# A change to a kernel

A Trainium2 kernel in raw Bass. Each change is traced through the code before it is run; then its result is given, and at the end why.

## The inputs

From the reference program:

~~~python
kernel_name = 'mk_adaln_ffn_d2_seqx_r8_a4c9dd'
~~~

The reference program's inputs, by name, type and shape:

~~~text
x: float32 [128, 32, 512]
itok_B_78_3631: int32 [128]
itok_B_3_7: int32 [128]
L0_cond_log_dt: float32 [32]
L0_cond_C: float32 [32, 64, 2]
L0_cond_log_A_real: float32 [32, 64]
L0_cond_A_imag: float32 [32, 64]
L0_cond_D: float32 [32]
L0_ffn_base_w: float32 [512, 512]
L0_ffn_base_b: float32 [512]
L0_ffn_A: float32 [64, 512]
L0_ffn_B: float32 [16, 512, 64]
L0_ffn_router_w: float32 [16, 512]
L1_cond_weight: float32 [8, 512, 512]
L1_ffn_weight: float32 [512, 512]
L1_ffn_bias: float32 [512]
L1_ffn_centroids: float32 [64, 512]
L1_ffn_assignments: int32 [512]
~~~

## The kernel

This version passes the check below. Parts that the changes do not touch are left out, as marked.

~~~python
import math
from contextlib import ExitStack
import concourse.bass as bass
from concourse import mybir
P = 128
B, H, L = 128, 32, 512
LB = L // P
NM = 64
E, R = 16, 64
NP = E * R // P
AR = R + E
IDS = 8
C = 64
GH = 4
NG = H // GH
# ... lines 16 to 24 stand in the diff
FA, FB = 16, 32
KPITCH = L + P
SCALING = 0.5
# ... lines 28 to 34 stand in the diff
I32 = mybir.dt.int32
U32 = mybir.dt.uint32
ALU = mybir.AluOpType
ACT = mybir.ActivationFunctionType
AX = mybir.AxisListType.X
def build(nc, x, lengths, adapter_ids, log_dt, ssm_c, log_a_real, a_imag, ssm_d, base_w, base_b,
          lora_a, lora_b, router_w, cond_w, ffn_w, ffn_bias, centroids, assignments, out):
    ctx = ExitStack()
    def sem(name):
        return ctx.enter_context(nc.semaphore(name))
    def alloc(stack, name, shape, dt=F32):
        return stack.enter_context(nc.sbuf_tensor(name, shape, dt))
    k_dram = nc.dram_tensor("k_rev", (2, H, KPITCH), F32, kind="Internal").ap()
    x1_dram = nc.dram_tensor("x1_sorted", (B * H, L), F32, kind="Internal").ap()
    with ctx:
        ident = alloc(ctx, "ident", [P, P])
        tile_id = alloc(ctx, "tile_adapter", [1, NTD], I32)
        tile_src = alloc(ctx, "tile_of_part", [1, NTD], I32)
        sort_row = alloc(ctx, "sorted_row", [P, NG], U32)
        sort_now = alloc(ctx, "sorted_row_of_group", [P, 1], U32)
        slot_off = alloc(ctx, "slot_threshold_added", [P, NTD])
        slot_row = alloc(ctx, "slot_out_row", [P, NTD], U32)
        w_id = alloc(ctx, "cond_w", [P, LB, L])
        onehot = alloc(ctx, "centroids_then_assignments", [C, L])[:, :]
        cent_raw = onehot
# ... lines 60 to 153 left out
        slot_v = carve(TB * NTD).rearrange("p (q t) -> p q t", q=TB)
        match = carve(TB * NTD).rearrange("p (q t) -> p q t", q=TB)
        h_less = carve(1)
        pad_add = carve(1)
        row_f = carve(NTD)
        row_pad = carve(NTD)
        l0.close()
        l1 = ExitStack()
        mwc = alloc(l1, "merged_w_and_c", [P, IDS, LB, 2, 2, HALF], F32R)
        fold = ExitStack()
        w_sp = [alloc(fold, f"cond_w_{m}", [P, LB, L], F32R) for m in ("hi", "lo")]
        wf = [alloc(fold, f"ffn_wT_and_centroidsT_{n}", [P, LB, 2, HALF], F32R) for n in ("hi", "lo")]
# ... lines 166 to 191 stand in the diff
        def bank(name):
            return ctx.enter_context(nc.psum_tensor(name, [P, 512], F32))
        accp = [ctx.enter_context(nc.psum_tensor(f"acc{j}", [P, 2, 512], F32)) for j in range(GH // 2)]
        acc = [accp[i // 2][:, i % 2, :] for i in range(GH)]
# ... lines 196 to 202 stand in the diff
        s_db = sem("d_and_base_b_loaded")
        s_w0l = sem("base_w_loaded")
        s_arl = sem("a_router_loaded")
        s_bl = sem("lora_b_loaded")
# ... lines 207 to 211 left out
        s_dn = sem("dve_layer1_chain")
# ... lines 213 to 266 left out
        m_ps = sem("merged_in_psum")
        m_hi = sem("merged_hi")
        m_lo = sem("merged_lo")
        s_l1l = sem("ffn_bias_loaded")
        s_asg = sem("assignments_loaded")
        s_l1c = sem("layer1_consts")
        xd_ps = sem("dots_x1T_in_psum")
# ... lines 274 to 279 stand in the diff
        dt_exp = sem("dots_exp_ready")
        cnt_ps = sem("hit_counts_in_psum")
        cs_rdy = sem("cluster_sel_ready")
        rs_ps = sem("row_sel_in_psum")
        s_rl = [sem(f"rows_loaded_{n}") for n in range(RB)]
        xe_ps = sem("x1T_in_psum")
        xe_hi = sem("x1T_hi")
        xe_lo = sem("x1T_lo")
# ... lines 288 to 296 stand in the diff
                return bw[part][:, k, :]
            if k < NP + LB:
                return w0[part][:, k - NP, :]
            if k < NWT:
                return arw[part][:, :, :]
            if k < NWT + LB:
                return wf[part][:, k - NWT, :, 0:L // 2]
            return wf[part][:, :, :, L // 2:HALF]
        def weight_in_psum(k, cols):
            src = acc[k % GH][:, 0:cols]
            if k == NWT - 1:
                return src.rearrange("p (k c) -> p k c", k=LB)
            if k < NWT:
                return src
# ... lines 311 to 316 stand in the diff
                self.others = {}
            def after(self, ins, other=None):
                if other is not None:
                    self.others[other.name] = self.others.get(other.name, 0) + 1
                    ins.then_inc(other, 1)
                    self.eng.wait_ge(other, self.others[other.name])
                    return
                self.n += 1
                ins.then_inc(self.s, 1)
                self.eng.wait_ge(self.s, self.base + self.n)
        def load_x(sp, n, i, g):
            sp.dma_start(xg[n][:, i, :], x[:, bass.ds(GH * g + i, 1), :].rearrange("b h l -> b (h l)")
                         ).then_inc(s_x[n][i], 16)
        hankel = bass.AP(k_dram.tensor, 0, [[1, P], [H * KPITCH, 2], [KPITCH, H], [1, L]])
        def load_hankel(sp, g, i):
            src = hankel[:, :, bass.ds(GH * g + i, 1), :].rearrange("p s h l -> p s (h l)")
            sp.dma_start(sk[i][:, :, :].bitcast(F32), src).then_inc(s_sk[i], 16)
        @block.sync
        def _(sp):
            def twice(t):
                return bass.AP(t.tensor, 0, [[NM, H], [0, 2], [1, NM]])
# ... lines 338 to 340 left out
            sp.dma_start(dt_bc, bass.AP(log_dt.tensor, 0, [[0, P], [1, H]])).then_inc(s_par, 16)
            sp.dma_start(len_i, bass.AP(lengths.tensor, 0, [[0, P], [1, B]])).then_inc(s_len, 16)
# ... lines 343 to 345 left out
            sp.dma_start(w_id[:, :, :], base_w.rearrange("(a p) l -> p a l", p=P)).then_inc(s_w0l, 16)
# ... lines 347 to 352 left out
            sp.dma_start(b0_bc[:, :], bass.AP(base_b.tensor, 0, [[0, P], [1, L]])).then_inc(s_db, 16)
            sp.dma_start(ids_ri, bass.AP(adapter_ids.tensor, 0, [[0, P], [1, B]])).then_inc(s_ids, 16)
# ... lines 355 to 359 left out
            sp.dma_start(w_id[:, :, :], ffn_w.rearrange("(a p) o -> p a o", p=P)).then_inc(s_fwl, 16)
# ... lines 361 to 371 left out
            def load_block(e, k):
                cols = slice(P * k, P * k + P)
                src = cw[bass.ds(e, 1), :, :, cols].rearrange("e p a k -> p (e a) k")
                sp.dma_start(w_id[:, :, cols], src).then_inc(s_cwl[k], 16)
# ... lines 376 to 378 left out
            sp.dma_start(onehot.bitcast(I32), bass.AP(assignments.tensor, 0, [[0, C], [1, L]])).then_inc(s_asg, 16)
# ... lines 380 to 383 left out
            with sp.Fori(0, (NG - 2) // XB) as t:
# ... lines 385 to 391 left out
            with sp.Fori(0, IDS - 1) as e:
# ... lines 393 to 396 left out
                sp.wait_ge(x1_st[n], 16 * len(range(n, NG, XB)))
            sp.wait_ge(t_rdy, 5)
            x1_tiles = x1_dram.rearrange("(t p) l -> t p l", p=P)
            def load_rows(t, dst, s):
# ... lines 401 to 429 stand in the diff
            return t.rearrange("p (h o) -> p h o", o=1).broadcast_to([P, H, n])
        def row(t, n):
            return t.rearrange("p (o b) -> p o b", o=1).broadcast_to([P, H, n])
# ... lines 433 to 439 stand in the diff
            chain.after(g.affine_select(out=ident[:, :], in_=ident[:, :], compare_op=ALU.not_equal, fill=1.0, base=0,
                            pattern=[[-1, P]], channel_multiplier=1), s_id)
            chain.after(g.memset(d_add, 0.0))
# ... lines 443 to 456 left out
            chain.after(g.iota(slot_v, [[1, TB], [TB, NTD]], base=0, channel_multiplier=0, **imprecise), s_sort)
# ... lines 458 to 472 left out
            for a in range(4):
                g.tensor_copy(w_rev[:, a, :].rearrange("p (k q) -> p k q", q=P),
                              w_id[:, a, :].rearrange("p (k q) -> p k q", q=P)[:, :, ::-1]).then_inc(s_rev, 1)
# ... lines 476 to 489 left out
            def x_bias(h, n, i):
                pool.wait_ge(u_ps, h + 1)
                g.tensor_tensor(xg[n][:, i, :], xg[n][:, i, :], b0_bc[:, :], ALU.add).then_inc(xb_rdy, 1)
# ... lines 493 to 497 left out
            last_row = pool.to_reg(B * H - 1)
# ... lines 499 to 503 left out
            def sorted_rows(gr):
                g.tensor_copy(sort_now[:, :], sort_row[:, bass.ds(gr, 1)]).then_inc(sn_rdy, 1)
            def scatter(gr, n, last):
# ... lines 507 to 510 left out
                g.indirect_dma_start(x1_groups, bass.IndirectOffsetOnAxis(ap=sort_now[:, 0:1], axis=0),
                                     xg[n][:, :, :].rearrange("p i l -> p (i l)"), None, bounds_check=last_group,
                                     oob_is_err=False).then_inc(x1_st[n], 16)
            def group(gr, n, stores):
                first, last = isinstance(gr, int) and gr == 0, isinstance(gr, int) and gr == NG - 1
                nxt = GH * gr + GH
                if not first:
                    scatter(gr - 1, (n - 1) % XB, False)
                if not last:
                    y_low(nxt, 0)
                g_low(gr, 0)
                g_low(gr, 1)
                for i in range(1, GH):
                    if not last:
                        y_low(nxt + i, i)
                    g_low(gr, i + 1)
                    if i == 1 and not first:
                        pool.wait_ge(x1_st[(n - 1) % XB], 16 * stores)
                        sorted_rows(gr)
                for i in range(GH - 1):
                    if not last:
                        x_bias(nxt + i, (n + 1) % XB, i)
                    g_low(gr, i + 5)
                if first:
# ... lines 535 to 537 left out
            with pool.Fori(0, (NG - 2) // XB) as t:
# ... lines 539 to 542 left out
            pool.wait_ge(t_rdy, 5)
            pool.wait_ge(m_ps, LB * IDS)
            g.memset(hitmax[:, :, :], 0.0).then_inc(s_l1c, 1)
# ... lines 546 to 574 stand in the diff
            act.wait_ge(s_par, 64)
            a.activation(S["dt"], dt_bc, ACT.Exp).then_inc(s_dt, 1)
            act.wait_ge(s_parT, 1)
            a.activation(S["ear"], par[:, 0, :], ACT.Exp).then_inc(s_dt, 1)
            act.wait_ge(s_t0, 1)
            a.activation(S["ea"], S["nal"], ACT.Exp, scale=-1.0).then_inc(s_mags, 1)
            a.activation(S["tnh"], S["nal"], ACT.Tanh, scale=-0.5).then_inc(s_mags, 1)
            act.wait_ge(s_mag, 2)
            a.activation(v_mag, v_mag, ACT.Exp, scale=-1.0).then_inc(s_mags, 1)
            a.activation(a_mag, a_mag, ACT.Exp, scale=-float(FB)).then_inc(s_mags, 1)
            act.wait_ge(s_t0, 2)
            a.activation(S["sn"], S["t0"], ACT.Sin, scale=TURN).then_inc(s_sin, 1)
            a.activation(S["sh"], S["t0"], ACT.Sin, scale=TURN / 2).then_inc(s_sin, 1)
            act.wait_ge(s_fr, 1)
            a.activation(a_ph, a_ph, ACT.Sin, scale=TURN).then_inc(s_sin, 1)
            act.wait_ge(s_fr, 2)
            a.activation(v_ph, v_ph, ACT.Sin, scale=TURN).then_inc(s_sin, 1)
            for k in range(NWT):
                act.wait_ge(s_wps, k + 1)
                cols = LB * AR if k == NWT - 1 else L
                a.activation(weight_out(k, 0), weight_in_psum(k, cols), ACT.Copy).then_inc(s_whi, 1)
            def layer1_weight_high(k):
# ... lines 597 to 599 left out
                a.activation(weight_out(NWT + k, 0), weight_in_psum(NWT + k, L if k < LB else LB * C), ACT.Copy
                             ).then_inc(s_whi, 1)
            def split_high(e, k):
# ... lines 603 to 605 left out
                else:
                    act.wait_ge(m_ps, LB * e + k - 3)
                a.activation(w_sp[0][:, :, P * k:P * k + P], w_id[:, :, P * k:P * k + P], ACT.Copy).then_inc(cw_hi, 1)
            def u_high(h, i, first=False):
# ... lines 610 to 612 left out
                a.activation(uT[i % 2][0][:, :, :], wb[0][:, :], ACT.Copy).then_inc(u_hi, 1)
            def y_high(h, i, first=False):
# ... lines 615 to 617 left out
                a.activation(yT[0][:, :, i, :], y32[i % 2][:, :, :], ACT.Copy).then_inc(y_hi, 1)
            def ar_evac(gr):
                act.wait_ge(ar_ps, gr + 1)
                a.activation(lgT[:, :], wb[0][R:AR, :], ACT.Copy).then_inc(ar_ev, 1)
                a.activation(res[0:R, :], wb[0][0:R, :], ACT.Copy).then_inc(ar_ev, 1)
            def g_high(gr, j):
# ... lines 624 to 626 left out
                a.activation(gT[j % 2][0][:, :], g32[j % 2][:, :], ACT.Copy).then_inc(g_hi, 1)
# ... lines 628 to 635 left out
            def group(gr, last):
                nxt = GH * gr + GH
# ... lines 638 to 641 left out
                a.activation(rex[:, :, :], rex[:, :, :], ACT.Exp).then_inc(r_exp, 1)
                if not last:
                    u_high(nxt, 0)
                    y_high(nxt, 0)
                    u_high(nxt + 1, 1)
                act.wait_ge(ct_ps, gr + 1)
                a.activation(cTs[:, :], bb[1][0:2 * E, :], ACT.Copy).then_inc(ct_sb, 1)
                g_high(gr, 0)
                g_high(gr, 1)
                for i in range(1, GH):
                    if not last:
                        y_high(nxt + i, i)
                        if i + 1 < GH:
                            u_high(nxt + i + 1, i + 1)
# ... lines 656 to 660 left out
            with act.Fori(0, NG - 1) as gr:
                group(gr, False)
            group(NG - 1, True)
            def x_high(t, n, ps, hi):
                act.wait_ge(ps, t + 1)
# ... lines 666 to 672 stand in the diff
                             accp[k % 2][:, :, 0:HALF], ACT.Copy).then_inc(m_hi, 1)
            for n in range(XB):
                act.wait_ge(x1_st[n], 16 * len(range(n, NG, XB)))
            with act.Fori(0, IDS - 1) as e:
                for k in range(LB):
                    merged_high(e, k)
# ... lines 679 to 712 stand in the diff
                for half in range(2):
                    v.tensor_copy(modes[:, 2 + q, NM * half:NM * half + NM], c_raw[:, :, q]).then_inc(s_stk, 1)
            dve.wait_ge(s_len, 16)
            chain.after(v.tensor_copy(len_f, len_i))
            dve.wait_ge(s_cst, 6)
            for k in range(LB):
                chain.after(v.tensor_scalar(mask[:, k, :], len_f, pos[:, k:k + 1], None, ALU.is_gt))
            dve.wait_ge(s_parP, 1)
            v.tensor_copy(par, bb[0][:, 0:4 * H].rearrange("p (q h) -> p q h", q=4)).then_inc(s_parT, 1)
            dve.wait_ge(s_parT, 1)
            dve.wait_ge(s_dt, 2)
            def tt(o, x0, x1, op):
                chain.after(v.tensor_tensor(S.get(o, o) if isinstance(o, str) else o,
                                            S[x0] if isinstance(x0, str) else x0,
                                            S[x1] if isinstance(x1, str) else x1, op))
            def ts(o, x0, s0, s1, op0, op1):
                chain.after(v.tensor_scalar(S[o] if isinstance(o, str) else o,
                                            S[x0] if isinstance(x0, str) else x0, s0, s1, op0, op1))
# ... lines 731 to 735 left out
            ts("tr", "tu", MAGIC, MAGIC, ALU.add, ALU.subtract)
# ... lines 737 to 775 left out
            for half, (f1, s1, f2, s2) in enumerate((("cr", 2.0, "ci", -2.0), ("ci", -2.0, "cr", -2.0))):
                rows = slice(NM * half, NM * half + NM)
# ... lines 778 to 785 left out
            v.tensor_tensor(a_ph[:, 0, :, :], a_ph[:, 0, :, :], a_ph[:, 1, :, :], ALU.add).then_inc(s_uv, 1)
# ... lines 787 to 802 left out
            def before(t, of):
# ... lines 804 to 836 left out
            def sort_places():
# ... lines 838 to 845 left out
                v.tensor_scalar(sort_row[:, :], g_iota, place[:, 5:6], None, ALU.add).then_inc(t_rdy, 1)
# ... lines 847 to 854 left out
            def sort_tables():
                dve.wait_ge(t_tab, 1)
                slot1 = wb[1][:, 0:NTD]
                v.tensor_scalar(slot_off[:, :], slot1, 0.5, 1e30, ALU.is_lt, ALU.mult).then_inc(t_rdy, 1)
                chain.after(v.tensor_scalar(row_f, slot1, float(H), h_less, ALU.mult, ALU.add))
                chain.after(v.tensor_scalar(row_pad, slot1, 0.5, pad_add, ALU.is_lt, ALU.mult))
                v.tensor_tensor(slot_row[:, :], row_f, row_pad, ALU.add).then_inc(t_rdy, 1)
                v.tensor_copy(tile_id[:, :], wb[1][0:1, 64:64 + NTD]).then_inc(t_rdy, 1)
                v.tensor_copy(tile_src[:, :], wb[1][0:1, 128:128 + NTD]).then_inc(t_rdy, 1)
# ... lines 864 to 873 left out
            def gated(gr, j):
# ... lines 875 to 877 left out
                v.tensor_tensor(g32[j % 2][:, :], bb[j % 2][:, :], res[:, :], ALU.mult).then_inc(g_mul, 1)
            def routing(gr):
                ch = Chain(dve, s_rt, ROUTE * gr)
# ... lines 881 to 925 left out
            def group(gr, n, last, first=False):
                nxt = GH * gr + GH
# ... lines 928 to 939 left out
                for i in range(1, GH):
                    if not last:
                        y_mask(nxt + i, i)
                        if i + 1 < GH:
                            u_low(nxt + i + 1, i + 1)
                    gated(gr, i + 1)
                    if first:
                        (sort_one_hot, sort_starts, sort_parts)[i - 1]()
                for j in range(GH + 1, NP):
                    gated(gr, j)
                    if first and j > GH + 1:
                        (sort_places, sort_slots)[j - GH - 2]()
                for i in range(GH):
                    dve.wait_ge(a_done, GH * gr + i + 1)
                    dve.wait_ge(xb_rdy, GH * gr + i + 1)
                    v.tensor_tensor(xg[n][:, i, :], acc[i][:, :], xg[n][:, i, :], ALU.add).then_inc(x1_rdy, 1)
                if first:
                    sort_tables()
            group(0, 0, False, True)
            with dve.Fori(0, (NG - 2) // XB) as t:
# ... lines 960 to 962 left out
            def x_low(t, n, hi, lo):
                dve.wait_ge(hi, t + 1)
                v.tensor_tensor(xts[n][1][:, :, :], wb[n][:, :].rearrange("p (k b) -> p k b", k=LB),
# ... lines 966 to 998 stand in the diff
                                accp[k % 2][:, :, 0:HALF],
                                mwc[:, bass.ds(e, 1), k, 0, :, :].rearrange("p e h c -> p (e h) c").bitcast(F32),
                                ALU.subtract).then_inc(m_lo, 1)
            with dve.Fori(0, IDS - 1) as e:
# ... lines 1003 to 1007 left out
            dve.wait_ge(s_l1c, 3)
            dve.wait_ge(t_rdy, 5)
            dve.wait_ge(s_asg, 16)
# ... lines 1011 to 1059 stand in the diff
            pe.wait_ge(s_id, 1)
            pe.wait_ge(s_stk, 4)
            for q in range(4):
                last = nc.tensor.transpose(bb[0][:, H * q:H * q + H], modes[:, q, :], ident[0:H, 0:H])
            last.then_inc(s_parP, 1)
            def weight(k):
                if k >= GH:
                    pe.wait_ge(s_wlo, k - GH + 1)
                bank = acc[k % GH]
# ... lines 1069 to 1071 left out
                elif k < NP + LB:
# ... lines 1073 to 1075 left out
                elif k < NWT:
                    pe.wait_ge(s_rev, 5)
                    src = [(ar_rev[:, P * a:P * a + P], AR * a) for a in range(LB)]
                elif k < NWT + LB:
                    a0 = k - NWT
                    pe.wait_ge(s_fwl, 32)
                    src = [(w_id[:, a, P * a0:P * a0 + P], P * a) for a in range(4)]
                else:
                    src = [(cent_raw[:, P * a:P * a + P], C * a) for a in range(LB)]
                for s, at in src:
                    rows, cols = s.shape[0], s.shape[1]
# ... lines 1087 to 1104 left out
            def y_conv(h, i, loads):
                pe.wait_ge(u_lo, h + 1)
                pe.wait_ge(s_sk[i], 16 * loads)
# ... lines 1108 to 1114 left out
            def ar_project(gr):
                pe.wait_ge(y_lo, GH * gr + GH)
                steps = [(a, b, k) for a, b in ((0, 0), (1, 0), (0, 1)) for k in range(LB)]
# ... lines 1118 to 1136 left out
            def gates(gr, j):
                if j >= 2:
                    pe.wait_ge(g_mul, NP * gr + j - 1)
                mm(bb[j % 2][:, :], sel[:, j, :], cTs[:, :], start=True, stop=True).then_inc(bc_ps, 1)
# ... lines 1141 to 1175 left out
            def group(gr, n, last, loads, first=False):
                nxt, n2 = GH * gr + GH, (n + 1) % XB
# ... lines 1178 to 1193 left out
                for i in range(1, GH):
                    if not last:
                        pe.wait_ge(y_ms, nxt + i)
# ... lines 1197 to 1211 left out
            with pe.Fori(0, (NG - 2) // XB) as t:
# ... lines 1213 to 1215 left out
            def transpose_rows(src, bank):
                for k in range(LB):
                    last = nc.tensor.transpose(wb[bank][:, P * k:P * k + P], src[:, P * k:P * k + P], ident[:, :])
                return last
            def merge(e, k):
                pe.wait_ge(cw_lo, LB * e + k + 1)
                if isinstance(e, int) and e == 0 and k < 2:
                    pe.wait_ge(x1_rdy, GH * NG + 2 * k + 2)
                else:
                    pe.wait_ge(m_lo, LB * e + k - 1)
                steps = [(a, b, o) for a, b in ((0, 0), (0, 1), (1, 0)) for o in range(LB)]
                for s in steps:
                    a, b, o = s
                    for h in range(2):
                        m = mm(accp[k % 2][:, h, 0:HALF], w_sp[a][:, o, P * k:P * k + P], wf[b][:, o, h, :],
                               start=s == steps[0], stop=s == steps[-1])
                m.then_inc(m_ps, 1)
            for k in range(LB):
                merge(0, k)
# ... lines 1235 to 1316 stand in the diff
_OUTS = [((B, H, L), "float32")]
def kernel(**inputs):
    import numpy as _np
    import concourse.bacc as _bacc
# ... lines 1321 to 1324 left out
    for name in _INS:
        a = _np.ascontiguousarray(inputs[name])
        arrays[f"in_{name}_dram"] = a
        args.append(nc.dram_tensor(f"in_{name}_dram", a.shape, _mybir.dt.from_np(a.dtype), kind="ExternalInput").ap())
    for i, (shape, dtype) in enumerate(_OUTS):
        dt = _mybir.dt.from_np(_np.dtype(dtype))
        args.append(nc.dram_tensor(f"out_{i}_dram", shape, dt, kind="ExternalOutput").ap())
# ... lines 1332 to 1335 left out
~~~

## The check

Each version is built for the chip and then run in the instruction-level simulator with its race detector on. The run must end, and the outputs must be finite and agree with the reference within bounds. A version can fail by a data race, a semaphore race, a deadlock, NaN or inf, wrong values, a read of memory that it has not written, or a refusal by the build. The simulator fills memory that was never written with NaN and refuses most reads of bytes that still belong to an earlier tile. The race detector takes semaphore waits and drains, with what follows from them, as order. Queue order serves between TensorE's matmuls and transposes, except in the row-tile case below; on another engine it does not order a compute instruction's write after an earlier compute instruction's read, whatever the distance. It also counts as data races, when nothing orders them, two engines on one PSUM bank and 32-partition quadrant, reads included; two matmuls from different row tiles of one tiling mode into one bank and quadrant; and two Pool instructions in which different Q7 cores both read or both write the same 16 partitions, the cores being counted from each operand's start partition. A wait on an engine's compute instruction covers its earlier compute instructions. Most reads of SBUF or PSUM bytes last written under another tensor's name are refused, padding included.

## Change 1, to the kernel above

~~~diff
--- before.py
+++ after.py
@@ -16,9 +16,20 @@
 XB = 3
 TB = 4
 NT = B // TB + IDS - 1
-TD = 5
-TK = 3
-NTD = TD * IDS
+TD = 8
+TS = 5
+NTD = TD * TS
+TURNS = [(2, 4, 7), (2, 5), (2, 4, 7), (2, 5), (2, 5)]
+KEEP = [len(turns) for turns in TURNS]
+ORDER = [TD * st + (TURNS[st].index(w) if w in TURNS[st] else w + sum(v > w for v in TURNS[st]))
+         for st in range(TS) for w in range(TD)]
+HOLD = [t for t in ORDER if t % TD < KEEP[t // TD]]
+NH = len(HOLD)
+LATER = [t for t in range(NT) if t not in HOLD]
+NL = len(LATER)
+ENDS = [e for i in range(NL) for e in [(True, i)] + ([(False, i // 2)] if i % 2 and i // 2 < NH else [])]
+NB = 15
+PARTS = {0: (0,), 1: (1,), 2: (2,), 3: (3, 4)}
 RB = 6
 WIDE = 2 * (L // 2 + C // 2)
 HALF = WIDE // 2
@@ -28,7 +39,6 @@
 MAGIC = 1.5 * 2.0 ** 23
 TURN = 6.283185
 ROUTE = 24
-DOTS = 6
 NWT = LB + 1 + NP
 F32 = mybir.dt.float32
 F32R = mybir.dt.float32r
@@ -166,26 +176,21 @@
         xts = [[alloc(fold, f"x1T_{m}_{n}", [P, LB, P], F32R) for m in ("hi", "lo")] for n in range(2)]
         rows2 = [alloc(fold, f"dots_rows_{n}", [P, L]) for n in range(2)]
         dots = alloc(fold, "dots", [P, TD, C])
-        dexp = alloc(fold, "dots_exp", [P, TD, C])
-        hits = alloc(fold, "hits", [P, TD, C])
         hitmax = alloc(fold, "hit_any_of_step", [P, TD, C])
         dmax = alloc(fold, "dots_max", [P, TD])
         dsum = alloc(fold, "dots_sum", [P, TD])
         dthr = alloc(fold, "dots_threshold", [P, TD])
         query = alloc(fold, "query_sel", [P, NTD])
+        hitany = alloc(fold, "hit_any", [P, C])
+        ones = alloc(fold, "ones", [P, P])
+        csel = alloc(fold, "cluster_sel", [C, P])
+        cidx = alloc(fold, "cluster_index", [C, 1])
         fold.close()
-        rows = [t[:, :] for t in rows2] + [w_id[:, n, :] for n in range(LB)]
-        outt = [alloc(l1, f"out_tile_{n}", [P, L])[:, :] for n in range(RB)]
-        dense = [alloc(l1, f"dense_{n}", [P, L]) for n in range(2)]
-        dsel = [alloc(l1, f"dense_sel_{n}", [P, L]) for n in range(RB)]
+        x1_rows = [t[:, :] for t in rows2] + [w_id[:, n, :] for n in range(LB)]
+        kept = [alloc(l1, f"dense_tile_{n}", [P, L])[:, :] for n in range(NB)]
         rowsel = alloc(l1, "row_sel", [P, L])
         b1_bc = alloc(l1, "ffn_bias_bc", [P, L])
-        row_now = [alloc(l1, f"out_row_of_tile_{n}", [P, 1], U32) for n in range(RB)]
-        hitany = alloc(l1, "hit_any", [P, C])
-        ones = alloc(l1, "ones", [P, P])
-        csel = alloc(l1, "cluster_sel", [C, P])
-        cidx = alloc(l1, "cluster_index", [C, 1])
-        assert (2 * RB + 2 + 2) * L + 8 * RB + C + 2 * P + 8 <= 4 * LB * L + 2 * LB * WIDE
+        assert (NB + 2) * L <= 4 * LB * L + 2 * LB * WIDE // 2 * 2
         l1.close()
         k_split = [yT[n][0:FA, :, :, :].rearrange("a k i b -> a (k i b)")[:, 0:H * FB]
                    .rearrange("a (h b) -> a h b", h=H) for n in range(2)]
@@ -196,7 +201,11 @@
         wb = [bank(f"work{i}") for i in range(2)]
         bb = [bank(f"bcast{i}") for i in range(2)]
         db = acc[2:] + acc[:2] + [t[:, :] for t in bb]
-        dotb = [[t[:, :] for t in bb], acc[:2]]
+        free, home = list(range(NH, NB)), {}
+        for later, i in ENDS:
+            home[later, i] = free.pop(0) if later else i
+            free.append(home[later, i])
+        uses = [[e for e in ENDS if home[e] == n] for n in range(NB)]
         s_par = sem("params_loaded")
         s_ids = sem("ids_loaded")
         s_len = sem("lengths_loaded")
@@ -274,6 +283,8 @@
         xd_hi = sem("dots_x1T_hi")
         xd_lo = sem("dots_x1T_lo")
         dm_ps = sem("dots_in_psum")
+        dk_ev = sem("keep_tile_copied")
+        kp_ev = sem("kept_tile_evacuated")
         dt_half = sem("dots_halves_copied")
         dt_ev = sem("dots_evacuated")
         dt_sh = sem("dots_shifted_ready")
@@ -288,9 +299,10 @@
         ft_ps = sem("dense_in_psum")
         ft_ev = sem("dense_evacuated")
         ft_sel = sem("dense_selected")
+        kp_sel = sem("kept_tile_selected")
         o_rdy = sem("out_tile_ready")
-        row_rdy = sem("out_rows_of_tile_ready")
-        s_out = [sem(f"out_stored_{n}") for n in range(RB)]
+        ok_rdy = sem("out_of_kept_tile_ready")
+        s_out = [sem(f"out_stored_{n}") for n in range(NB)]
         block = ctx.enter_context(nc.Block())
         def weight_out(k, part):
             if k < NP:
@@ -311,6 +323,10 @@
             if k < NWT + LB:
                 return src.rearrange("p (h c) -> p h c", h=2)
             return src.rearrange("p (k h c) -> p k h c", k=LB, h=2)
+        def row_load(g):
+            return 16 * (g // RB + 1)
+        def end_of(later, i):
+            return ENDS.index((later, i))
         class Chain:
             def __init__(self, eng, s, base=0):
                 self.eng, self.s, self.base, self.n = eng, s, base, 0
@@ -401,29 +417,24 @@
                 src = sp.value_load(tile_src[0:1, bass.ds(t, 1)], min_val=0, max_val=B // TB - 1)
                 sp.dma_start(dst, x1_tiles[bass.ds(src, 1), :, :].rearrange("t p l -> (t p) l")
                              ).then_inc(s, 16)
-            for w in range(TD):
-                if w == 2:
+            for g in range(NTD):
+                if g == 2:
                     sp.wait_ge(cw_lo, LB * IDS)
-                load_rows(w, rows[w], s_rl[w])
-            with sp.Fori(1, IDS) as st:
-                for w in range(TD):
-                    sp.wait_ge(xd_ps, TD * st + w - TD + 1)
-                    load_rows(TD * st + w, rows[w], s_rl[w])
-            for n in range(RB):
-                if n < TD:
-                    sp.wait_ge(xd_ps, NTD - TD + n + 1)
-                load_rows(n, rows[n], s_rl[n])
-            sp.wait_ge(m_ps, LB * IDS)
-            sp.dma_start(b1_bc[:, :], bass.AP(ffn_bias.tensor, 0, [[0, P], [1, L]])).then_inc(s_l1l, 16)
-            with sp.Fori(1, NT // RB) as c:
-                for n in range(RB):
-                    sp.wait_ge(o_rdy, RB * c + n + 1)
-                    load_rows(RB * c + n, rows[n], s_rl[n])
-            for t in range(NT // RB * RB, NT):
-                sp.wait_ge(o_rdy, t + 1)
-                load_rows(t, rows[t % RB], s_rl[t % RB])
-            for n in range(RB):
-                sp.wait_ge(s_out[n], 16 * len(range(n, NT, RB)))
+                if g >= RB:
+                    sp.wait_ge(xd_ps, g - RB + 1)
+                load_rows(ORDER[g], x1_rows[g % RB], s_rl[g % RB])
+                if g == 2:
+                    sp.wait_ge(m_ps, LB * IDS)
+                    sp.dma_start(b1_bc[:, :], bass.AP(ffn_bias.tensor, 0, [[0, P], [1, L]])).then_inc(s_l1l, 16)
+            for f, (later, i) in enumerate(ENDS):
+                if f < RB:
+                    sp.wait_ge(xd_ps, NTD + f - RB + 1)
+                else:
+                    was_later, j = ENDS[f - RB]
+                    sp.wait_ge(o_rdy if was_later else ok_rdy, j + 1)
+                load_rows(LATER[i] if later else HOLD[i], x1_rows[(NTD + f) % RB], s_rl[(NTD + f) % RB])
+            for n in range(NB):
+                sp.wait_ge(s_out[n], 16 * len(uses[n]))
         S = {name: small[:, k, :] for k, name in enumerate(
             "dt ear th nal tu tr t0 ea tnh sn sh em1 t1 t2 t3 er1 ei den rden gr gi cr ci k1 k2 u32 r32 t32".split())}
         def bc(t, n):
@@ -433,7 +444,6 @@
         @block.gpsimd
         def _(pool):
             g = nc.gpsimd
-            pool.sem_inc(o_rdy, RB)
             chain = Chain(pool, s_pool)
             imprecise = dict(allow_small_or_imprecise_dtypes=True)
             chain.after(g.memset(ident[:, :], 0.0))
@@ -546,29 +556,19 @@
             g.memset(ones[:, :], 1.0).then_inc(s_l1c, 1)
             g.iota(cidx[:, :], [[0, 1]], base=0, channel_multiplier=1, **imprecise).then_inc(s_l1c, 1)
             out_rows = out.rearrange("b h l -> (b h) l")
-            def next_row(t, n, stores):
-                if not (isinstance(stores, int) and stores == 0):
-                    pool.wait_ge(s_out[n], 16 * stores)
-                g.tensor_copy(row_now[n][:, :], slot_row[:, bass.ds(t, 1)]).then_inc(row_rdy, 1)
-            def finish(t, n, loads):
-                pool.wait_ge(ft_sel, t + 1)
-                pool.wait_ge(s_rl[n], 16 * (loads + (IDS if n < TD else 0)))
-                pool.wait_ge(row_rdy, t + 1)
-                g.tensor_tensor(outt[n], dsel[n][:, :], rows[n], ALU.add).then_inc(o_rdy, 1)
-                pool.wait_ge(o_rdy, t + RB + 1)
-                next_row(t + 1, (n + 1) % RB, loads - 1 + (n + 1) // RB)
-                g.indirect_dma_start(out_rows, bass.IndirectOffsetOnAxis(ap=row_now[n][:, 0:1], axis=0),
-                                     outt[n], None, bounds_check=last_row, oob_is_err=False
+            def store(later, i):
+                t, n = LATER[i] if later else HOLD[i], home[later, i]
+                pool.wait_ge(o_rdy if later else ok_rdy, i + 1)
+                g.indirect_dma_start(out_rows, bass.IndirectOffsetOnAxis(ap=slot_row[:, t:t + 1], axis=0),
+                                     kept[n], None, bounds_check=last_row, oob_is_err=False
                                      ).then_inc(s_out[n], 16)
-            pool.wait_ge(m_ps, LB * IDS)
-            next_row(0, 0, 0)
-            for t in range(RB):
-                finish(t, t, 1)
-            with pool.Fori(1, NT // RB) as c:
-                for n in range(RB):
-                    finish(RB * c + n, n, c + 1)
-            for t in range(NT // RB * RB, NT):
-                finish(t, t % RB, t // RB + 1)
+            for f, (later, i) in enumerate(ENDS):
+                if later:
+                    pool.wait_ge(ft_sel, i + 1)
+                    pool.wait_ge(s_rl[(NTD + f) % RB], row_load(NTD + f))
+                    g.tensor_tensor(kept[home[later, i]], kept[home[later, i]], x1_rows[(NTD + f) % RB], ALU.add
+                                    ).then_inc(o_rdy, 1)
+                store(later, i)
         @block.scalar
         def _(act):
             a = nc.scalar
@@ -666,7 +666,7 @@
                 a.activation(xts[n][0][:, :, :], wb[n][:, :], ACT.Copy).then_inc(hi, 1)
             def dots_exp(st):
                 act.wait_ge(dt_sh, st + 1)
-                a.activation(dexp[:, :, :], dots[:, :, :], ACT.Exp, scale=10.0).then_inc(dt_exp, 1)
+                a.activation(dots[:, :, :], dots[:, :, :], ACT.Exp, scale=10.0).then_inc(dt_exp, 1)
             def merged_high(e, k):
                 act.wait_ge(m_ps, LB * e + k + 1)
                 a.activation(mwc[:, bass.ds(e, 1), k, 0, :, :].rearrange("p e h c -> p (e h) c"),
@@ -679,34 +679,21 @@
                     split_high(e + 1, k)
             for k in range(LB):
                 merged_high(IDS - 1, k)
-            def dots_step(st, n, first):
-                for w in range(TD):
-                    x_high(TD * st + w, (n + w) % 2, xd_ps, xd_hi)
-                    if w == 2 and not first:
-                        dots_exp(st - 1)
-            dots_step(0, 0, True)
-            with act.Fori(0, IDS // 2 - 1) as t:
-                for n in range(2):
-                    dots_step(2 * t + n + 1, 1 - n, False)
-            dots_step(IDS - 1, 1, False)
+            for g in range(NTD):
+                x_high(g, g % 2, xd_ps, xd_hi)
+                if g % TD == 2 and g > TD:
+                    dots_exp(g // TD - 1)
             x_high(0, 0, xe_ps, xe_hi)
             x_high(1, 1, xe_ps, xe_hi)
-            dots_exp(IDS - 1)
-            for n in range(1, RB):
-                x_high(n + 1, (n + 1) % 2, xe_ps, xe_hi)
-            with act.Fori(1, NT // RB) as c:
-                for n in range(RB):
-                    x_high(RB * c + n + 1, (n + 1) % 2, xe_ps, xe_hi)
-            for t in range(NT // RB * RB + 1, NT):
-                x_high(t, t % 2, xe_ps, xe_hi)
+            dots_exp(TS - 1)
+            for i in range(2, NL):
+                x_high(i, i % 2, xe_ps, xe_hi)
         @block.vector
         def _(dve):
             v = nc.vector
             dve.sem_inc(x1_rdy, GH)
-            dve.sem_inc(dt_ev, 4)
             dve.sem_inc(xd_lo, 2)
             dve.sem_inc(xe_lo, 2)
-            dve.sem_inc(ft_ev, RB)
             chain = Chain(dve, s_dve)
             dve.wait_ge(s_par, 64)
             for q in range(2):
@@ -966,33 +953,45 @@
                                 xts[n][0][:, :, :].bitcast(F32), ALU.subtract).then_inc(lo, 1)
             def per_tile(t):
                 return t.rearrange("p (t o) -> p t o", o=1).broadcast_to([P, TD, C])
-            def dots_part(st, n, part):
-                ch = Chain(dve, s_dn, DOTS * st + (0, 0, 1, 3, 5)[part])
+            def keep(t):
+                j = HOLD.index(t)
+                dve.wait_ge(dm_ps, ORDER.index(t) + 1)
+                if j == 0:
+                    dve.wait_ge(s_l1l, 16)
+                v.tensor_tensor(kept[j].rearrange("p (h c) -> p h c", h=2), accp[j % 2][:, :, 0:L // 2],
+                                b1_bc[:, :].rearrange("p (h c) -> p h c", h=2), ALU.add).then_inc(kp_ev, 1)
+                v.tensor_copy(dots[:, t % TD, :].rearrange("p (h c) -> p h c", h=2), accp[j % 2][:, :, L // 2:HALF]
+                              ).then_inc(dk_ev, 1)
+            ch = Chain(dve, s_dn)
+            def dots_part(st, part):
                 if part == 0:
                     dve.wait_ge(dm_ps, TD * st + TD)
-                    halves = [(slice(0, TK), dotb[n][0][:, 0:2 * C * TK].rearrange("p (t m c) -> p t m c", t=TK, m=2)),
-                              (slice(TK, TD), dotb[n][1][:, 0:2 * C * (TD - TK)]
-                               .rearrange("p (t m c) -> p t m c", t=TD - TK, m=2))]
-                    for ts_, h in halves:
-                        v.tensor_copy(dots[:, ts_, :], h[:, :, 1, :]).then_inc(dt_half, 1)
+                    first = KEEP[st]
+                    banks = [(slice(first, first + 4), bb[0][:, :]), (slice(first + 4, TD), bb[1][:, 0:2 * C * (TD - first - 4)])]
+                    for at, bank in banks:
+                        v.tensor_copy(dots[:, at, :], bank.rearrange("p (t m c) -> p t m c", m=2, c=C)[:, :, 1, :]
+                                      ).then_inc(dt_half, 1)
                     dve.wait_ge(dt_half, 2 * st + 2)
-                    for ts_, h in halves:
-                        v.tensor_tensor(dots[:, ts_, :], dots[:, ts_, :], h[:, :, 0, :], ALU.add).then_inc(dt_ev, 1)
+                    for at, bank in banks:
+                        v.tensor_tensor(dots[:, at, :], dots[:, at, :],
+                                        bank.rearrange("p (t m c) -> p t m c", m=2, c=C)[:, :, 0, :], ALU.add
+                                        ).then_inc(dt_ev, 1)
                 elif part == 1:
-                    dve.wait_ge(dt_ev, 2 * st + 6)
+                    dve.wait_ge(dt_ev, 2 * st + 2)
+                    dve.wait_ge(dk_ev, sum(KEEP[:st + 1]))
                     ch.after(v.reduce_max(dmax[:, :], dots[:, :, :], AX))
                     v.tensor_tensor(dots[:, :, :], dots[:, :, :], per_tile(dmax[:, :]), ALU.subtract
                                     ).then_inc(dt_sh, 1)
                 elif part == 2:
                     dve.wait_ge(dt_exp, st + 1)
-                    ch.after(v.reduce_sum(dsum[:, :], dexp[:, :, :], AX))
-                    ch.after(v.scalar_tensor_tensor(dthr[:, :], dsum[:, :], 0.01, slot_off[:, bass.ds(TD * st, TD)],
+                    ch.after(v.reduce_sum(dsum[:, :], dots[:, :, :], AX))
+                    ch.after(v.scalar_tensor_tensor(dthr[:, :], dsum[:, :], 0.01, slot_off[:, TD * st:TD * st + TD],
                                                     ALU.mult, ALU.add))
                 elif part == 3:
-                    ch.after(v.tensor_tensor(hits[:, :, :], dexp[:, :, :], per_tile(dthr[:, :]), ALU.is_gt))
-                    ch.after(v.reduce_max(query[:, bass.ds(TD * st, TD)], hits[:, :, :], AX))
+                    ch.after(v.tensor_tensor(dots[:, :, :], dots[:, :, :], per_tile(dthr[:, :]), ALU.is_gt))
+                    ch.after(v.reduce_max(query[:, TD * st:TD * st + TD], dots[:, :, :], AX))
                 else:
-                    ch.after(v.tensor_tensor(hitmax[:, :, :], hitmax[:, :, :], hits[:, :, :], ALU.max))
+                    ch.after(v.tensor_tensor(hitmax[:, :, :], hitmax[:, :, :], dots[:, :, :], ALU.max))
             def merged_low(e, k):
                 dve.wait_ge(m_hi, LB * e + k + 1)
                 v.tensor_tensor(mwc[:, bass.ds(e, 1), k, 1, :, :].rearrange("p e h c -> p (e h) c"),
@@ -1011,49 +1010,50 @@
             v.tensor_copy(onehot, onehot.bitcast(I32)).then_inc(cs_rdy, 1)
             dve.wait_ge(cs_rdy, 1)
             v.tensor_scalar(onehot, onehot, cidx[:, 0:1], None, ALU.is_equal).then_inc(cs_rdy, 1)
-            def dots_step(st, n, first):
-                for w in range(TD):
-                    x_low(TD * st + w, (n + w) % 2, xd_hi, xd_lo)
-                    if not first:
-                        dots_part(st - 1, 1 - n, w)
-            dots_step(0, 0, True)
-            with dve.Fori(0, IDS // 2 - 1) as t:
-                for n in range(2):
-                    dots_step(2 * t + n + 1, 1 - n, False)
-            dots_step(IDS - 1, 1, False)
+            for g in range(NTD):
+                x_low(g, g % 2, xd_hi, xd_lo)
+                for part in PARTS.get(g % TD, ()):
+                    if g >= TD:
+                        dots_part(g // TD - 1, part)
+                if g and ORDER[g - 1] in HOLD:
+                    keep(ORDER[g - 1])
             x_low(0, 0, xe_hi, xe_lo)
-            dots_part(IDS - 1, 1, 0)
+            dots_part(TS - 1, 0)
             x_low(1, 1, xe_hi, xe_lo)
-            for part in range(1, TD):
-                dots_part(IDS - 1, 1, part)
-            ch = Chain(dve, s_dn, DOTS * IDS)
-            ch.after(v.reduce_max(hitany[:, :], hitmax[:, :, :].rearrange("p t c -> p c t"), AX))
+            for part in range(1, 5):
+                dots_part(TS - 1, part)
+            v.reduce_max(hitany[:, :], hitmax[:, :, :].rearrange("p t c -> p c t"), AX).then_inc(cs_rdy, 1)
             x_low(2, 0, xe_hi, xe_lo)
             dve.wait_ge(cnt_ps, 1)
             v.tensor_scalar(csel[:, :], bb[0][0:C, 0:P], 0.5, None, ALU.is_gt).then_inc(cs_rdy, 1)
             dve.wait_ge(rs_ps, 1)
             v.tensor_copy(rowsel[:, :], bb[1][:, :]).then_inc(cs_rdy, 1)
-            dve.wait_ge(cs_rdy, 4)
+            dve.wait_ge(cs_rdy, 5)
             dve.wait_ge(s_l1l, 16)
-            def select(t, n):
-                dve.wait_ge(ft_ps, t + 1)
-                v.tensor_tensor(dense[n % 2][:, :], db[n][:, :], b1_bc[:, :], ALU.add).then_inc(ft_ev, 1)
-                dve.wait_ge(ft_ev, t + RB + 1)
-                dve.wait_ge(o_rdy, t + 1)
-                v.scalar_tensor_tensor(dsel[n][:, :], dense[n % 2][:, :], query[:, bass.ds(t, 1)],
-                                       rowsel[:, :], ALU.mult, ALU.mult).then_inc(ft_sel, 1)
-            for n in range(RB):
-                if n > 1:
-                    x_low(n + 1, (n + 1) % 2, xe_hi, xe_lo)
-                select(n, n)
-            with dve.Fori(1, NT // RB) as c:
-                for n in range(RB):
-                    x_low(RB * c + n + 1, (n + 1) % 2, xe_hi, xe_lo)
-                    select(RB * c + n, n)
-            for t in range(NT // RB * RB, NT):
-                if t + 1 < NT:
-                    x_low(t + 1, (t + 1) % 2, xe_hi, xe_lo)
-                select(t, t % RB)
+            def select(i):
+                n = home[True, i]
+                dve.wait_ge(ft_ps, i + 1)
+                before = uses[n].index((True, i))
+                if before:
+                    dve.wait_ge(s_out[n], 16 * before)
+                v.tensor_tensor(kept[n], db[i % RB], b1_bc[:, :], ALU.add).then_inc(ft_ev, 1)
+                dve.wait_ge(ft_ev, i + 1)
+                v.scalar_tensor_tensor(kept[n], kept[n], query[:, LATER[i]:LATER[i] + 1], rowsel[:, :],
+                                       ALU.mult, ALU.mult).then_inc(ft_sel, 1)
+            def select_kept(j, f):
+                dve.wait_ge(kp_ev, j + 1)
+                v.scalar_tensor_tensor(kept[j], kept[j], query[:, HOLD[j]:HOLD[j] + 1], rowsel[:, :],
+                                       ALU.mult, ALU.mult).then_inc(kp_sel, 1)
+                dve.wait_ge(kp_sel, j + 1)
+                dve.wait_ge(s_rl[(NTD + f) % RB], row_load(NTD + f))
+                v.tensor_tensor(kept[j], kept[j], x1_rows[(NTD + f) % RB], ALU.add).then_inc(ok_rdy, 1)
+            for f, (later, i) in enumerate(ENDS):
+                if later:
+                    if 2 < i + 1 < NL:
+                        x_low(i + 1, (i + 1) % 2, xe_hi, xe_lo)
+                    select(i)
+                else:
+                    select_kept(i, f)
         @block.tensor
         def _(pe):
             mm = nc.tensor.matmul
@@ -1235,82 +1235,89 @@
             with pe.Fori(1, IDS) as e:
                 for k in range(LB):
                     merge(e, k)
-            def transpose_tile(st, w, n):
-                pe.wait_ge(xd_lo, TD * st + w + 1)
-                pe.wait_ge(s_rl[w], 16 * (st + 1))
-                transpose_rows(rows[w], (n + w) % 2).then_inc(xd_ps, 1)
-            def dots_tile(st, w, n):
-                t = TD * st + w
-                pe.wait_ge(xd_lo, t + 3)
-                if w == 0:
-                    pe.wait_ge(dt_ev, 2 * st + 2)
-                ad = pe.value_load(tile_id[0:1, bass.ds(t, 1)], min_val=0, max_val=IDS - 1)
-                bank, at = (dotb[n][0], 2 * C * w) if w < TK else (dotb[n][1], 2 * C * (w - TK))
+            def transpose_tile(g):
+                pe.wait_ge(xd_lo, g + 1)
+                pe.wait_ge(s_rl[g % RB], row_load(g))
+                transpose_rows(x1_rows[g % RB], g % 2).then_inc(xd_ps, 1)
+            def adapter(t):
+                return pe.value_load(tile_id[0:1, t:t + 1], min_val=0, max_val=IDS - 1)
+            def dots_tile(g, t):
+                st, at = t // TD, t % TD - KEEP[t // TD]
+                pe.wait_ge(xd_lo, g + 3)
+                if st and at == 0:
+                    pe.wait_ge(dt_ev, 2 * st)
+                ad = adapter(t)
+                to = bb[at // 4][:, 2 * C * (at % 4):2 * C * (at % 4) + 2 * C]
                 for a in range(2):
-                    halves = slice(0, 2 - a)
-                    to = bank[:, at:at + C * (2 - a)].rearrange("p (m h c) -> p m h c", m=2 - a, h=2)
+                    out4 = to[:, 0:C * (2 - a)].rearrange("p (m h c) -> p m h c", m=2 - a, h=2)
                     for k in range(LB):
-                        m = mm(to, xts[(n + w) % 2][a][:, k, :],
-                               mwc[:, bass.ds(ad, 1), k, halves, :, L // 2:HALF].rearrange("p e m h c -> p (e m) h c"),
+                        m = mm(out4, xts[g % 2][a][:, k, :],
+                               mwc[:, bass.ds(ad, 1), k, 0:2 - a, :, L // 2:HALF].rearrange("p e m h c -> p (e m) h c"),
                                start=(a == k == 0), stop=(a == 1 and k == LB - 1))
                 m.then_inc(dm_ps, 1)
-            def dots_step(st, n, last=False):
-                for w in range(TD):
-                    if w + 1 < TD:
-                        transpose_tile(st, w + 1, n)
-                    elif last:
-                        transpose_first()
-                    else:
-                        transpose_tile(st + 1, 0, 1 - n)
-                    dots_tile(st, w, n)
-            def transpose_first():
-                pe.wait_ge(xd_lo, NTD + 1)
-                pe.wait_ge(s_rl[0], 16 * (IDS + 1))
-                transpose_rows(rows[0], 0).then_inc(xe_ps, 1)
-            pe.wait_ge(m_lo, LB * IDS)
-            transpose_tile(0, 0, 0)
-            with pe.Fori(0, IDS // 2 - 1) as t:
-                for n in range(2):
-                    dots_step(2 * t + n, n)
-            dots_step(IDS - 2, 0)
-            dots_step(IDS - 1, 1, True)
-            def row_select():
-                pe.wait_ge(s_l1c, 3)
-                pe.wait_ge(s_dn, DOTS * IDS + 1)
-                mm(bb[0][0:C, 0:P], hitany[:, :], ones[:, :], start=True, stop=True).then_inc(cnt_ps, 1)
-                pe.wait_ge(cs_rdy, 3)
-                mm(bb[1][:, :], csel[:, :], onehot, start=True, stop=True).then_inc(rs_ps, 1)
-            def dense_tile(t, n, loads):
-                if not (isinstance(t, int) and t + 1 == NT):
-                    nxt = n + 1
-                    pe.wait_ge(xe_lo, t + 2)
-                    if isinstance(t, int) and t == 0:
-                        pe.wait_ge(xd_lo, NTD + 2)
-                    pe.wait_ge(s_rl[nxt % RB], 16 * (loads + nxt // RB + (IDS if nxt % RB < TD else 0)))
-                    transpose_rows(rows[nxt % RB], nxt % 2).then_inc(xe_ps, 1)
-                pe.wait_ge(xe_lo, t + 3)
-                pe.wait_ge(ft_ev, t + 1)
-                if isinstance(t, int) and t in (2, 3):
-                    pe.wait_ge(dt_ev, 2 * IDS + t + 1)
-                if isinstance(t, int) and t in (4, 5):
-                    pe.wait_ge(cs_rdy, t - 1)
-                e = pe.value_load(tile_id[0:1, bass.ds(t, 1)], min_val=0, max_val=IDS - 1)
+            def kept_tile(g, t):
+                j = HOLD.index(t)
+                pe.wait_ge(xd_lo, g + 3)
+                if j >= 2:
+                    pe.wait_ge(kp_ev, j - 1)
+                    pe.wait_ge(dk_ev, j - 1)
+                ad = adapter(t)
                 steps = [(a, b, k) for a, b in ((0, 0), (0, 1), (1, 0)) for k in range(LB)]
                 for s in steps:
                     a, b, k = s
-                    m = mm(db[n].rearrange("p (h c) -> p h c", h=2), xts[n % 2][a][:, k, :],
+                    for h in range(2):
+                        m = mm(accp[j % 2][:, h, 0:HALF], xts[g % 2][a][:, k, :],
+                               mwc[:, bass.ds(ad, 1), k, b, h, :].rearrange("p e c -> p (e c)"),
+                               start=s == steps[0], stop=s == steps[-1])
+                m.then_inc(dm_ps, 1)
+            def transpose_later(i):
+                if i < 2:
+                    pe.wait_ge(xd_lo, NTD + i + 1)
+                else:
+                    pe.wait_ge(xe_lo, i + 1)
+                g = NTD + end_of(True, i)
+                pe.wait_ge(s_rl[g % RB], row_load(g))
+                transpose_rows(x1_rows[g % RB], i % 2).then_inc(xe_ps, 1)
+            pe.wait_ge(m_lo, LB * IDS)
+            transpose_tile(0)
+            for g in range(NTD):
+                if g + 1 < NTD:
+                    transpose_tile(g + 1)
+                else:
+                    transpose_later(0)
+                if ORDER[g] in HOLD:
+                    kept_tile(g, ORDER[g])
+                else:
+                    dots_tile(g, ORDER[g])
+            def row_select():
+                pe.wait_ge(s_l1c, 3)
+                pe.wait_ge(cs_rdy, 3)
+                mm(bb[0][0:C, 0:P], hitany[:, :], ones[:, :], start=True, stop=True).then_inc(cnt_ps, 1)
+                pe.wait_ge(cs_rdy, 4)
+                mm(bb[1][:, :], csel[:, :], onehot, start=True, stop=True).then_inc(rs_ps, 1)
+            def dense_tile(i):
+                pe.wait_ge(xe_lo, i + 3)
+                if i >= RB:
+                    pe.wait_ge(ft_ev, i - RB + 1)
+                elif i < 4:
+                    pe.wait_ge(kp_ev, NH)
+                    pe.wait_ge(dk_ev, NH)
+                else:
+                    pe.wait_ge(cs_rdy, i)
+                e = adapter(LATER[i])
+                steps = [(a, b, k) for a, b in ((0, 0), (0, 1), (1, 0)) for k in range(LB)]
+                for s in steps:
+                    a, b, k = s
+                    m = mm(db[i % RB].rearrange("p (h c) -> p h c", h=2), xts[i % 2][a][:, k, :],
                            mwc[:, bass.ds(e, 1), k, b, :, 0:L // 2].rearrange("p e h c -> p (e h) c"),
                            start=s == steps[0], stop=s == steps[-1])
                 m.then_inc(ft_ps, 1)
-            for n in range(RB):
-                dense_tile(n, n, 1)
-                if n == 1:
+            for i in range(NL):
+                if i + 1 < NL:
+                    transpose_later(i + 1)
+                dense_tile(i)
+                if i == 1:
                     row_select()
-            with pe.Fori(1, NT // RB) as c:
-                for n in range(RB):
-                    dense_tile(RB * c + n, n, c + 1)
-            for t in range(NT // RB * RB, NT):
-                dense_tile(t, t % RB, t // RB + 1)
 _INS = ["x", "itok_B_78_3631", "itok_B_3_7", "L0_cond_log_dt", "L0_cond_C", "L0_cond_log_A_real", "L0_cond_A_imag",
         "L0_cond_D", "L0_ffn_base_w", "L0_ffn_base_b", "L0_ffn_A", "L0_ffn_B", "L0_ffn_router_w",
         "L1_cond_weight", "L1_ffn_weight", "L1_ffn_bias", "L1_ffn_centroids", "L1_ffn_assignments"]
~~~

### Trace

1. Diff in order.
   - Constants: TD=8, TS=5, NTD=40, KEEP=[3,2,3,2,2], NH=12, NL=27, NB=15.
   - Allocation: `dexp` and `hits` go. `hitany`, `ones`, `csel`, `cidx` move into `fold`. `outt`, `dense`, `dsel`, `row_now` become 15 `kept` tiles.
   - PSUM and semaphores: `dotb` goes, `home`/`uses` come. New are `dk_ev`, `kp_ev`, `kp_sel`, `ok_rdy` and 15 `s_out`.
   - SP: unrolled row loads over six buffers.
   - Pool: `store` straight from `slot_row`, add in place.
   - ACT: exp in place on `dots`.
   - DVE: `keep`, in-place dots parts, `select`, `select_kept`. The presets of `dt_ev`, `ft_ev`, `o_rdy` go.
   - PE: `kept_tile` into `accp`, `dots_tile` into `bb`, `dense_tile` into `db`.

2. Indices. Turn 0, TURNS (2,4,7), gives tiles 3,4,0,5,1,6,7,2; a (2,5) turn gives 2,3,0,4,5,1,6,7 plus the base. HOLD is 0,1,2,8,9,16,17,18,24,25,32,33. LATER is the other 27 of 39, and 12+27=39. Kept end 11 follows later 23, so all ends appear. Tile 39 is only a dots tile, as NTD stays 40.

3. Does `kept` overwrite live `fold` tensors? After `fold.close()` the new tiles start at `w_sp`. `w_sp` is 2·4·512=4096 floats and `wf` 2·4·576=4608, together 8704. `kept`, `rowsel`, `b1_bc` take 17·512=8704, so they end exactly where `xts` begins. The printed assert is looser, but the layout is exact.
   The first write there is the `b1_bc` DMA after `m_ps` 32, or `keep` after a `dm_ps` from later PE work. All merges have then read `w_sp` and `wf`, and merges waited for their writers through `cw_lo` and earlier weight waits.

4. Space. `fold` grows from four 320-float dots buffers to two of 512, plus 321 floats of moved tensors and 9 for wider statistics: 1335 to 1409 floats, 296 B plus padding. `mwc` is 147456 B and `fold` now 52740 B; the printed persistent tensors add about 11428 B, giving 211624 B of the about 208 KiB usable by the Trainium skill's SBUF page. Unprinted persistent allocations in lines 60 to 153 could matter, but those lines are left out. Printed lines show no overflow.

5. Is `dots` rewritten while step st is still in use? Parts 0,1,2,3+4 of step st-1 run at g%8=0,1,2,3. The earliest kept turn is 2, so its `keep` runs at g%8=3, after parts 3 and 4 in the loop body. Those use `ch.after`, which waits for each reader, so the write to `dots[:,0,:]` is ordered after the reads. For turn 7, `keep` runs at the next g%8=0 after part 0, on another slot, and part 1 waits `dk_ev >= sum(KEEP[:st+1])`. ACT's exp sits between `dt_sh` and `dt_exp`, at g=10,18,26,34 and once at the end; DVE waits `dt_exp` in part 2. Closed.

6. Dots banks. Turn 0 has five unkept tiles: four at 128 columns fill `bb[0]`, one goes to `bb[1][0:128]`. Turn 1 has six, using 256 columns of `bb[1]`. DVE reads exactly those with `m=1` then `m=0`, into slots `first` onward. PE's first tile of step st waits `dt_ev >= 2*st`, two increments a step with the preset gone. A `start` clears the bank's bits, but earlier groups there are finished. The PSUM page says data stays, so they survive.

7. `kept_tile` j writes two banks of `accp[j % 2]`, 288 columns each, a legal bank fit. For j=0,1 the guard is `m_lo` 32, after the merged copies read `accp`. For j=5 the waits are `kp_ev`,`dk_ev` 4, so tile 3 is fully evacuated. `dense_tile` 0 to 3 use the same banks as `acc` and wait both at 12. Tiles 4 and 5 wait `cs_rdy` 4 and 5, which are the `csel` and `rowsel` copies out of `bb`. Tile 6 waits `ft_ev` 1. No bank meets two engines.

8. Transposes. `transpose_tile(g+1)` waits `xd_lo >= g+2`; with preset 2 that is `x_low(g-1)`, the last reader of that `wb`. `xts` reuse follows because ACT waits `xd_ps`, issued after tile g-1, and TensorE matmuls complete in program order per its page. At the handover `transpose_later(0)` waits 41, `transpose_later(1)` 42, and i=2 waits `xe_lo` 3, which is `x_low(0)`. These agree.

9. Deadlock in the tail? ENDS starts L0,L1,K0,L2,L3,K1,L4,L5,K2,L6. SP loads f=6 (L4) after `o_rdy` 1, f=7 after `o_rdy` 2, f=8 after `ok_rdy` 1. DVE does `x_low(4)` before `select(3)`; that needs L4 loaded, hence only L0's end, already selected. `x_low(6)` before `select(5)` needs f=3, L2, and SP's earlier waits up to K0; all precede it on DVE. At the end L26 is f=38 and needs f=32, again earlier. `row_select` sits after `dense_tile(1)`, which needs only `x_low(1)`; DVE has then to finish the parts, which need ACT's exp after `x_high(1)`, available. `x_low(2)` needs `transpose_later(2)`, issued before `dense_tile(1)`. No cycle.

10. Buffer reuse. L0,L1,L2 live in 12,13,14; L3 takes 12 and waits `s_out[12]` 16; L5 takes 0 after K0's store, waiting `s_out[0]` 16. The second DMA on each semaphore starts only after that wait, so no shared in-flight count. `s_rl` counts are 16·(g//6+1); the next load on a semaphore follows a consumer that itself waited. SP's final wait uses `len(uses[n])`, nonzero for every n.

11. Ordering of the in-place work. `select` waits `ft_ev` before reading `kept[n]` again; Pool adds after `ft_sel`, stores after `o_rdy`. `select_kept` waits `kp_ev`, `kp_sel` and the row load. `cs_rdy` runs 1,2 for `onehot`, 3 `hitany`, 4 `csel`, 5 `rowsel`, all on DVE, matching the waits. `hitany` reads `hitmax` after the `ch.after` of part 4.

12. Operands. Pool touches only SBUF. `keep` and `select` take one PSUM input each. `slot_row[:, t:t+1]` is a static one-column U32 offset, written before `t_rdy` 5, which Pool waited for. Values: kept tiles compute (dense+bias)·query·rowsel+x1 like the later ones, with the same column order.

13. Weighing: every suspicion followed closes. The riskiest new access is `keep` writing `dots` while the previous step still owns it, closed by `ch.after` in parts 3 and 4. The residual doubt is SBUF room in unprinted lines. The forecast is a pass.

Verdict before the run: it passes the check (chance of passing: 82 in 100).

### Result

The version passed the check.

## Why change 1 passed

A near version failed with a data race:

~~~text
PsumBankConflict: PSUM bank conflict (core 0): Activation READ(acc0) and the earlier DVE READ(acc0) both use PSUM bank 0, partitions 0-31, and nothing orders them: the earlier instruction is DVE instruction #563 and engine Activation is only synchronized with DVE instructions through #561.
Prior Instruction I-3808 : DVE TensorCopy wait:S[dots_in_psum]>=1 out=[dt.float32@dots_set:[[512, 128], [1, 64]]] in=[dt.float32@acc0_set+256:[[1024, 128], [512, 2], [1, 32]]]  update:S[dots_of_kept_tile_copied]++1
[cut]
~~~

From that version to this one (the hunks that bear on the fault; 5 others are left out):

~~~diff
--- before.py
+++ after.py
@@ -672,9 +668,4 @@
                 act.wait_ge(dt_sh, st + 1)
                 a.activation(dots[:, :, :], dots[:, :, :], ACT.Exp, scale=10.0).then_inc(dt_exp, 1)
-            def keep(t):
-                j = HOLD.index(t)
-                act.wait_ge(dm_ps, ORDER.index(t) + 1)
-                a.activation(kept[j].rearrange("p (h c) -> p h c", h=2), accp[j % 2][:, :, 0:L // 2], ACT.Copy
-                             ).then_inc(kp_ev, 1)
             def merged_high(e, k):
                 act.wait_ge(m_ps, LB * e + k + 1)
@@ -691,6 +682,4 @@
             for g in range(NTD):
                 x_high(g, g % 2, xd_ps, xd_hi)
-                if g and ORDER[g - 1] in HOLD:
-                    keep(ORDER[g - 1])
                 if g % TD == 2 and g > TD:
                     dots_exp(g // TD - 1)
@@ -965,7 +954,11 @@
             def per_tile(t):
                 return t.rearrange("p (t o) -> p t o", o=1).broadcast_to([P, TD, C])
-            def dots_of_kept(t):
+            def keep(t):
                 j = HOLD.index(t)
                 dve.wait_ge(dm_ps, ORDER.index(t) + 1)
+                if j == 0:
+                    dve.wait_ge(s_l1l, 16)
+                v.tensor_tensor(kept[j].rearrange("p (h c) -> p h c", h=2), accp[j % 2][:, :, 0:L // 2],
+                                b1_bc[:, :].rearrange("p (h c) -> p h c", h=2), ALU.add).then_inc(kp_ev, 1)
                 v.tensor_copy(dots[:, t % TD, :].rearrange("p (h c) -> p h c", h=2), accp[j % 2][:, :, L // 2:HALF]
                               ).then_inc(dk_ev, 1)
@@ -1020,10 +1013,9 @@
             for g in range(NTD):
                 x_low(g, g % 2, xd_hi, xd_lo)
-                if g >= TD and g % TD == 0:
-                    dots_part(g // TD - 1, 0)
+                for part in PARTS.get(g % TD, ()):
+                    if g >= TD:
+                        dots_part(g // TD - 1, part)
                 if g and ORDER[g - 1] in HOLD:
-                    dots_of_kept(ORDER[g - 1])
-                if g >= TD and 0 < g % TD < 5:
-                    dots_part(g // TD - 1, g % TD)
+                    keep(ORDER[g - 1])
             x_low(0, 0, xe_hi, xe_lo)
             dots_part(TS - 1, 0)
~~~

The weakest place is the evacuation of a kept tile. `kept_tile` leaves two things in `accp[j % 2]`: the dense half in columns 0 to 255 and the dots half in columns 256 to 287 of both banks. In this version `keep` takes both out on the vector engine: `v.tensor_tensor(kept[j]...` and then `v.tensor_copy(dots[:, t % TD, :]...`. The scalar engine has no `accp` read left once the merges are done. PE reuses the banks only after `pe.wait_ge(kp_ev, j - 1)` and `pe.wait_ge(dk_ev, j - 1)`. For j = 0 and 1, `m_lo` at 32 covers the merge copies.

The near version split the pair. Its scalar `keep` and its vector `dots_of_kept` each waited only on `dm_ps`, so nothing ordered one engine against the other. The message names Activation READ(acc0) and a DVE TensorCopy from `acc0_set+256`, both in bank 0, partitions 0-31. The wait `dots_in_psum`>=1 marks the first turn, and the output at `dots` without an offset marks slot 0, so a kept tile went first there; that version's `ORDER` is not printed, and in this one tile 0 has the third turn and waits for 3. The Activation read is likely that tile's `keep`.

The deciding rule is in the message and in the Trainium skill's PSUM page: two engines may not use one bank and quadrant at once, reads included, even at disjoint columns.

On a chip. No chip run of this version is shown, and a pass in the simulator leaves that open.

The trace in hindsight. The forecast was right. Step 7 decided it, with the `kp_ev`, `dk_ev` and `m_lo` waits on `accp`. It did not say that both reads in `keep` sit on one engine, which is what the near version lacked.

Step 9 is false in "which needs only `x_low(1)`": `dense_tile(1)` also waits `kp_ev` and `dk_ev` at 12. The last `keep`, for tile 33 at turn g = 37, runs in the vector loop at g = 38, before `x_low(0)`, so the conclusion stands.

The sums recount: 8704 floats, 296 B of growth, 211624 B. Step 4 left room in lines 60 to 153 open; the pass settles that the build had space.

To carry over. When one PSUM tile is evacuated in two parts, check that both reads are on one engine or ordered by a wait: two engines reading disjoint columns of one bank and quadrant still collide.
